# A change to a kernel

A Trainium2 kernel in raw Bass. Each change is traced through the code before it is run; then its result is given, and at the end why.

## The kernel

This version passes the check below. Parts that the changes do not touch are left out, as marked.

~~~python
from contextlib import ExitStack
import concourse.bass as bass
from concourse import mybir
F32 = mybir.dt.float32
U8 = mybir.dt.uint8
BF16 = mybir.dt.bfloat16
F16 = mybir.dt.float16
I32 = mybir.dt.int32
U32 = mybir.dt.uint32
ALU = mybir.AluOpType
ACT = mybir.ActivationFunctionType
P = 128
EPS = 1e-5
TOP_K_RATIO = 0.3
HEADS0 = 4
TOP_K_EXPERTS = 8
MASKED = -1e35
FLOOR = -1e30
REMOVED = -3e38
N_BANKS = 8
# ... lines 21 to 28 stand in the diff
LIST_AT = 13
PAIR_FACTOR = 1821
PAIR_SHIFT = 14
SUM_FROM = 88
def gated_layers_kernel(nc, x, ctx_in, mask_ss, mask_bs, g_xattn, g_ffn, wq0, wk0, gamma_raw, gate_up, down,
                        wq1, bq1, wk1, bk1, router_w, w_gate_up, w_down, out):
    B, S, D = x.shape
    C = ctx_in.shape[2]
    NT = B * S // P
    HB = S // P
    NE0, _, GU = gate_up.shape
    I0 = GU // 2
    KC = D // P
    IC = I0 // P
    T = B * S
    NE, I1 = 2 * w_down.shape[0], w_down.shape[1]
# ... lines 45 to 48 left out
    SIM_SCALE = 1.0 / (float(C // HEADS0) ** 0.5 * HEADS0)
    SCORE_SCALE = float(C) ** -0.5
    x_f = x.rearrange("b s d -> (b s) d").rearrange("(t p) d -> p t d", p=P)
    out_f = out.rearrange("b s d -> (b s) d").rearrange("(t p) d -> p t d", p=P)
    ctx_f = ctx_in.rearrange("b s d -> (b s) d").rearrange("(t p) d -> p t d", p=P)
    NR = PHASES * NE
    REGION = -(-(T // PHASES) // CAP) * CAP
    NP = NE // 2
    PAIRS = PHASES * NP
    UNITS = 2 * PAIRS
    HT = NT // PHASES
    MAX_OVER = T * TOP_K_EXPERTS // CAP + 1
    def pair_of_experts(p):
        return NP - 1 - p if p < NP else p - NP
# ... lines 63 to 76 stand in the diff
        def sem(name):
            return stack.enter_context(nc.semaphore(name))
        ident = sb("ident", [P, P])
        xs = sb("xs", [P, NT, D])
        ctx_rows = sb("ctx_rows", [P, NT, C])
        ctx_t = sb("ctx_t", [C, T])
        w_rows = sb("w_rows", [C, 4, C])
        w_t = sb("w_t", [C, 4, C])
        bias1 = sb("bias1", [C, 2])
        proj_rows = sb("proj_t", [P, 4, T])
        proj_t = proj_rows[0:C]
        sim = sb("sim", [P, NT, S])
        work = sb("work", [P, NT, S])
        top8 = sb("top8", [P, NT, ROUNDS, 8])
        adj = sb("adj", [P, NT, S])
        scores = sb("scores", [P, NT, S])
        x3 = scores
        mask_s8 = sb("mask_s8", [P, HB, S], U8)
        mask_b8 = sb("mask_b8", [P, B, S], U8)
        pen_s = sb("pen_s", [P, HB, S])
        pen_b = sb("pen_b", [P, B, S])
        pen = sb("pen", [P, NT, S])
# ... lines 99 to 111 left out
        base = sb("base", [P, NT, D])
        xn = sb("xn", [P, NT, D])
# ... lines 114 to 119 left out
        y0_t = sb("y0_t", [P, KC, T])
# ... lines 121 to 129 left out
        l_top = sb("l_top", [P, NT, TOP_K_EXPERTS])
# ... lines 131 to 137 left out
        before = sb("before", [P, P], BF16)
# ... lines 139 to 143 left out
        place8 = sb("place8", [P, NT, TOP_K_EXPERTS])
        place_at = sb("place_at", [P, NT, TOP_K_EXPERTS], U32)
        x_rows = sb("x_rows", [P, NT, D])
        empty_rows = sb("empty_rows", [P, 2 * D])
        pick_w = sb("pick_w", [P, NT, TOP_K_EXPERTS])
# ... lines 149 to 153 left out
        region_id = sb("region_id", [P, NR])
        over_y_row = sb("over_y_row", [P, NR])
        pick_over = sb("pick_over", [P, NT, TOP_K_EXPERTS])
        pick_pair = sb("pick_pair", [P, NT, TOP_K_EXPERTS])
        pick_slot = sb("pick_slot", [P, NT, TOP_K_EXPERTS])
        pick_int = sb("pick_int", [P, NT, TOP_K_EXPERTS], I32)
        gather_at = sb("gather_at", [P, NT, TOP_K_EXPERTS], U32)
        over_of = sb("over_of", [P, 8])
        over_of_i = sb("over_of_i", [P, 2], I32)
        over_diag = sb("over_diag", [P, 3, P])
        over_list = sb("over_list", [1, 3, P], I32)
        over_total = sb("over_total", [1, 4], I32)
# ... lines 166 to 180 stand in the diff
        x_slots = [x_home[0:CAP, n * 2 * D:(n + 1) * 2 * D].rearrange("p (h d) -> p h d", h=2) for n in range(X_RING)]
        y_home = down_w[:].rearrange("p e i d -> p (e i d)")
        y_slots = [y_home[0:CAP, n * 2 * D:(n + 1) * 2 * D].rearrange("p (h d) -> p h d", h=2) for n in range(Y_RING)]
        x_slots_t = flat(silu0)[:, 0:2 * KC * CAP].rearrange("p (n k c) -> p n k c", n=2, k=KC)
        silu1 = flat(up0)[0:I1, 0:2 * CAP].rearrange("p (n c) -> p n c", n=2)
        h1_t = flat(up0)[0:I1, 2 * CAP:4 * CAP].rearrange("p (n c) -> p n c", n=2)
        picked = h0_t[:].rearrange("p n i t -> p (n i t)").rearrange("p (k n) -> p k n", k=TOP_K_EXPERTS)
        gathered = flat(work).rearrange("p (n d) -> p n d", n=G_RING)
        over_home, cut = flat(xn_t), [0]
        def over_buffer(n):
            cut.append(cut[-1] + n)
            return over_home[:, cut[-2]:cut[-1]]
        over_x_row = over_buffer(D)[0:CAP]
        over_x_t = over_buffer(KC * CAP).rearrange("p (k c) -> p k c", k=KC)
        over_wgu = over_buffer(KC * 2 * I1).rearrange("p (k n) -> p k n", k=KC)
        over_wd = over_buffer(D)[0:I1]
        over_silu, over_h = over_buffer(CAP)[0:I1], over_buffer(CAP)[0:I1]
        over_y = over_buffer(D)[0:CAP]
        picked_part = over_buffer(TOP_K_EXPERTS * NE).rearrange("p (k n) -> p k n", k=TOP_K_EXPERTS)
# ... lines 200 to 202 left out
        bank_filled = sem("bank_filled")
# ... lines 204 to 215 left out
        ebias_ready, exp_ready, dead_ready = sem("ebias_ready"), sem("exp_ready"), sem("dead_ready")
        l_neg_ready, e_ready, rw_ready = sem("l_neg_ready"), sem("e_ready"), sem("rw_ready")
        consts_ready, rows_ready, rows_cleared = sem("consts_ready"), sem("rows_ready"), sem("rows_cleared")
        x3_ready, x_rows_ready = sem("x3_ready"), sem("x_rows_ready")
        chosen_ready, place_ready = sem("chosen_ready"), sem("place_ready")
        placed_a = [sem(f"placed_a{g}") for g in range(TOP_K_EXPERTS // 2)]
        placed_b = [sem(f"placed_b{b}") for b in range(B // 2)]
        x_landed = [sem(f"x_landed{n}") for n in range(X_RING)]
        w_landed = [sem(f"w_landed{n}") for n in range(W_RING)]
        y_landed = [sem(f"y_landed{n}") for n in range(Y_RING)]
        xt_filled, xt_copied, gu_filled = sem("xt_filled"), sem("xt_copied"), sem("gu_filled")
        silu1_ready, h_ready, y_filled, y_ready = sem("silu1_ready"), sem("h_ready"), sem("y_filled"), sem("y_ready")
        over_diag_ready, over_list_filled, over_ready = sem("over_diag_ready"), sem("over_list_filled"), sem("over_ready")
        over_x, over_w, over_landed = sem("over_x"), sem("over_w"), sem("over_landed")
# ... lines 230 to 232 left out
        y_cleared, gather_at_ready, summed = sem("y_cleared"), sem("gather_at_ready"), sem("summed")
# ... lines 234 to 243 left out
        F_SIM[0], F_SIM[1] = add_fill("sim", "dve"), add_fill("sim", "act")
        F_CTX[1] = add_fill("ctx", "act")
        F_PROJ[0, 1], F_PROJ[1, 1] = add_fill("q0", "act"), add_fill("k0", "act")
        F_SIM[2], F_SIM[3] = add_fill("sim", "act"), add_fill("sim", "act")
# ... lines 248 to 250 left out
        for b in range(B):
            F_SCORE[b] = add_fill("score", "act")
        F_ADJT, F_XNT, F_YT, F_XNT2, F_LOGIT = {}, {}, {}, {}, {}
# ... lines 254 to 270 left out
        F_YT[0], F_YT[1] = add_fill("yt", "dve"), add_fill("yt", "dve")
# ... lines 272 to 283 left out
        F_YT[2], F_YT[3] = add_fill("yt", "dve"), add_fill("yt", "dve")
# ... lines 285 to 299 left out
        def tiles_of(b):
            return range(0, NT) if b is None else range(b * HB, (b + 1) * HB)
        def span(b):
            return slice(tiles_of(b).start, tiles_of(b).stop)
        def xn_t_view(k, b, permuted):
            if permuted:
                return xn_t[:, k].rearrange("p (f e b g) -> p f e b g", f=2, e=NE0, b=B // 2)[:, b // 2, :, b % 2, :]
# ... lines 307 to 316 left out
        def load_over_entry(eng, n, j, most):
            return eng.value_load(over_list[0:1, n, bass.ds(j, 1)], min_val=0, max_val=most)
        OVER_XT, OVER_Y, OVER_GU = 6, 6, 7
        def pick_of(n):
            phase, m = n // (HT * TOP_K_EXPERTS), n % (HT * TOP_K_EXPERTS)
            return phase * HT + m % HT, (TOP_K_EXPERTS - 1 - m // HT)
        PICKS = NT * TOP_K_EXPERTS
        block = stack.enter_context(nc.Block())
        @block.sync
        def _(sp):
            sp.dma_start(ctx_rows[:], ctx_f).then_inc(ld["ctx"], 16)
# ... lines 328 to 331 left out
            sp.dma_start(xs[:], x_f).then_inc(ld["x"], 16)
            sp.dma_start(gates[:, 0:2], g_xattn.rearrange("(a n) -> a n", a=1).to_broadcast([P, 2])).then_inc(ld["gates"], 16)
            sp.dma_start(gates[:, 2:4], g_ffn.rearrange("(a n) -> a n", a=1).to_broadcast([P, 2])).then_inc(ld["gates"], 16)
            sp.dma_start(gates[:, 4:5], gamma_raw.to_broadcast([P, 1])).then_inc(ld["gates"], 16)
            sp.dma_start(mask_s8[:], mask_ss.rearrange("(h p) m -> p h m", p=P)).then_inc(ld["ms"], 16)
            sp.dma_start(mask_b8[:].rearrange("p b s -> p (b s)"), mask_bs.rearrange("(a b) s -> a (b s)", a=1).to_broadcast([P, B * S])).then_inc(ld["mb"], 16)
            for e in range(NE0):
                sp.dma_start(gu_w[:, e], gate_up[e].rearrange("(k p) n -> p k n", p=P)).then_inc(ld["gu"], 16)
            for e in range(NE0):
                sp.dma_start(down_w[:, e], down[e].rearrange("(k p) n -> p k n", p=P)).then_inc(ld["down"], 16)
            sp.dma_start(router[:], router_w.rearrange("(k p) n -> p k n", p=P)).then_inc(ld["router"], 16)
            sp.wait_ge(rows_ready, 1)
# ... lines 344 to 351 stand in the diff
                n, e = w_slot(p), pair_of_experts(p)
                if p >= W_RING:
# ... lines 354 to 366 stand in the diff
                             rows_dram[pair_row(p):pair_row(p) + 2 * CAP].rearrange("(p h) d -> p (h d)", h=2)).then_inc(x_landed[n], 16)
            def load_over_weights(pair, half):
                sp.dma_start(over_wgu.rearrange("p k n -> p (k n)"),
                             w_gate_up[bass.ds(pair, 1), :, bass.ds(half, 1)].rearrange("a p h n -> p (a h n)")).then_inc(over_w, 16)
                sp.dma_start(over_wd, w_down[bass.ds(pair, 1), :, bass.ds(half, 1)].rearrange("a p h d -> p (a h d)")).then_inc(over_w, 16)
            def load_over_rows(first):
                sp.dma_start(over_x_row, rows_dram[bass.ds(first, 2 * CAP)].rearrange("(p h) d -> p h d", h=2)[:, 0]).then_inc(over_x, 16)
            def run_over():
                total_over = load_over(sp)
                with sp.Fori(0, total_over) as j:
                    first_next = load_over_entry(sp, 0, j + 1, NR * REGION)
                    pair_next = load_over_entry(sp, 1, j + 1, NP - 1)
                    half_next = load_over_entry(sp, 2, j + 1, 1)
                    sp.wait_ge(over_xt_filled, j + 1)
                    load_over_rows(first_next)
# ... lines 382 to 417 stand in the diff
                sp.dma_start(out_f[:, t], x3[:, t]).then_inc(stored, 16)
            sp.wait_ge(stored, 16 * NT)
            sp.wait_ge(over_x, total_over * 16 + 16)
            sp.wait_ge(over_w, total_over * 32 + 32)
            sp.sem_inc(over_begun, 1)
        @block.gpsimd
        def _(pool):
            pool.memset(ident[:], 0.0).then_inc(ident_zero, 1)
            pool.wait_ge(ident_zero, 1)
            pool.affine_select(out=ident[:], in_=ident[:], compare_op=ALU.not_equal, fill=1.0, base=0,
                               pattern=[[-1, P]], channel_multiplier=1).then_inc(ident_ready, 1)
            pool.memset(empty_rows[:], 0.0).then_inc(rows_ready, 1)
# ... lines 430 to 433 left out
            pool.iota(row_id[:], [[0, 1]], base=0, channel_multiplier=1, allow_small_or_imprecise_dtypes=True).then_inc(consts_ready, 1)
            pool.memset(twos_b[:], 2.0).then_inc(consts_ready, 1)
            pool.iota(region_id[:], [[1, NR]], base=0, channel_multiplier=0, allow_small_or_imprecise_dtypes=True).then_inc(consts_ready, 1)
            for n in range(PHASES):
                for h in range(2):
                    pool.iota(first_row[:, n].rearrange("p (q h) -> p q h", h=2)[:, :, h], [[2 * REGION, NP]], base=1 + h + n * NE * REGION,
                              channel_multiplier=0, allow_small_or_imprecise_dtypes=True).then_inc(consts_ready, 1)
            pool.wait_ge(consts_ready, 10)
            pool.affine_select(out=before[:], in_=twos_b[:], compare_op=ALU.is_gt, fill=0.0, base=0,
# ... lines 443 to 446 left out
            pool.tensor_scalar(pen_b[:], mask_b8[:], MASKED, None, ALU.mult).then_inc(pen_step, 1)
            pool.wait_ge(pen_step, 3)
            for b in range(B):
                for h in range(HB):
                    pool.tensor_tensor(pen[:, b * HB + h], pen_s[:, h], pen_b[:, b], ALU.add).then_inc(pen_ready, 1)
# ... lines 452 to 457 left out
            def up_times_silu(half, experts):
                for e in experts:
                    q = half * NE0 + e
                    emptied(pool, F_UP[q])
                    if q >= 2:
                        pool.wait_ge(bank_filled, F_DOWN[q - 2] + 1)
# ... lines 464 to 468 left out
            pool.tensor_scalar(a_scale[:], rstd[:, 0], coef[:, 2:3], 1.0, ALU.mult, ALU.add).then_inc(ab_ready, 1)
# ... lines 470 to 480 left out
            def scatter(t, k, placed):
                pool.indirect_dma_start(rows_dram, bass.IndirectOffsetOnAxis(ap=place_at[:, t, k:k + 1], axis=0),
                                        x_rows[:, t, :], None).then_inc(placed, 16)
            def place_first_half(placed_from, placed_to):
                for n in range(placed_from, placed_to):
                    g, t, k = n // (2 * HT), n // 2 % HT, 2 * (n // (2 * HT)) + n % 2
                    if n < 2 * HT and n % (2 * HB) == 0:
                        pool.wait_ge(rows_cleared, 16)
                        pool.wait_ge(place_ready, n // (2 * HB) + 1)
                        pool.wait_ge(x_rows_ready, HB * (n // (2 * HB) + 1))
                    scatter(t, k, placed_a[g])
# ... lines 492 to 499 left out
            place_first_half(13, HT * TOP_K_EXPERTS)
            for b in (2, 3):
                pool.wait_ge(place_ready, b + 1)
                pool.wait_ge(x_rows_ready, HB * (b + 1))
                for t in tiles_of(b):
                    for k in range(TOP_K_EXPERTS):
                        scatter(t, k, placed_b[b - B // 2])
            def gather(n):
# ... lines 508 to 510 left out
                pool.indirect_dma_start(gathered[:, n % G_RING], None, y_dram[0:Y_MAIN + Y_OVER] if t < HT else y_dram,
                                        bass.IndirectOffsetOnAxis(ap=gather_at[:, t, k:k + 1], axis=0)).then_inc(gather_landed[n % G_RING], 16)
# ... lines 513 to 515 left out
            y_stored(NP - 1)
            total_over = load_over(pool)
            pool.wait_ge(over_landed, total_over * 16 + 1)
            pool.sem_inc(over_begun, 1)
            pool.wait_ge(dead_ready, B)
# ... lines 521 to 523 left out
            for n in range(PICKS // 2, PICKS):
                if n % (2 * HT) == 0:
                    y_stored(PAIRS - 4 + (n - PICKS // 2) // (2 * HT))
                gather(n)
        @block.tensor
        def _(pe):
# ... lines 530 to 533 left out
            def transpose_ctx(half):
                begin(F_CTX[half])
                for t in range(NT // 2):
                    last = pe.transpose(bank(F_CTX[half])[0:C, t * P:(t + 1) * P], ctx_rows[:, half * (NT // 2) + t, :], ident[:])
                last.then_inc(bank_filled, 1)
            def project(w, half):
                i = F_PROJ[w, half]
                begin(i)
                pe.matmul(bank(i)[0:C, :], w_t[:, w, :], ctx_t[:, half * HALF:(half + 1) * HALF], start=True, stop=True).then_inc(bank_filled, 1)
            def query_times_key(layer, fill, b):
                begin(fill[b])
                for h in range(HB):
                    t = b * HB + h
                    last = pe.matmul(bank(fill[b])[:, h * S:(h + 1) * S], proj_t[:, 2 * layer, t * P:(t + 1) * P],
                                     proj_t[:, 2 * layer + 1, b * S:(b + 1) * S], start=True, stop=True)
                last.then_inc(bank_filled, 1)
# ... lines 550 to 555 left out
            last.then_inc(bank_filled, 1)
# ... lines 557 to 573 left out
            for b in range(B):
                query_times_key(1, F_SCORE, b)
            def transpose_adj(b):
                i = F_ADJT[b]
                begin(i)
                pe.wait_ge(adj_ready, HB * (b + 1))
                for h in range(HB):
                    for m in range(HB):
                        last = pe.transpose(bank(i)[:, h * S + m * P:h * S + (m + 1) * P],
                                            adj[:, b * HB + m, h * P:(h + 1) * P], ident[:])
                last.then_inc(bank_filled, 1)
            def transpose_normed(fill, rows, ready, b):
                i = fill[b]
                begin(i)
                pe.wait_ge(ready, HB * (b + 1))
                for k in range(KC):
                    for h in range(HB):
                        last = pe.transpose(bank(i)[:, k * S + h * P:k * S + (h + 1) * P],
                                            rows[:, b * HB + h, k * P:(k + 1) * P], ident[:])
                last.then_inc(bank_filled, 1)
            def expert_down0(q):
# ... lines 595 to 601 left out
                last.then_inc(bank_filled, 1)
            def expert_gate_up0(q):
                half, e = q // NE0, q % NE0
                for part, fill in enumerate((F_GATE[q], F_UP[q])):
                    begin(fill)
                    for ic in range(IC):
                        for k in range(KC):
                            c = part * I0 + ic * P
                            last = pe.matmul(bank(fill)[:, ic * TE:(ic + 1) * TE], gu_w[:, e, k, c:c + P],
                                             xn_t[:, k, half * HALF + e * TE:half * HALF + (e + 1) * TE], start=k == 0, stop=k == KC - 1)
                    last.then_inc(bank_filled, 1)
            def transpose_y0(b):
                emptied(pe, F_DOWN[b // 2 * NE0 + NE0 - 1])
                i = F_YT[b]
                begin(i)
                for h in range(HB):
                    for k in range(KC):
                        t = b * HB + h
                        last = pe.transpose(bank(i)[:, h * D + k * P:h * D + (k + 1) * P],
                                            y0_t[:, k, t * P:(t + 1) * P], ident[:])
                last.then_inc(bank_filled, 1)
            def router_logits(b):
# ... lines 624 to 626 left out
                for h in range(HB):
                    t = b * HB + h
# ... lines 629 to 631 left out
                last.then_inc(bank_filled, 1)
            transpose_adj(0)
            transpose_adj(1)
            transpose_normed(F_XNT, xn, xn_ready, 0)
            transpose_normed(F_XNT, xn, xn_ready, 1)
# ... lines 637 to 646 left out
            transpose_normed(F_XNT, xn, xn_ready, 2)
# ... lines 648 to 650 left out
            transpose_normed(F_XNT, xn, xn_ready, 3)
# ... lines 652 to 656 left out
            transpose_normed(F_XNT2, x_rows, x_rows_ready, 0)
            transpose_normed(F_XNT2, x_rows, x_rows_ready, 1)
# ... lines 659 to 664 left out
            def rank_rows(b):
# ... lines 666 to 668 left out
                for h in range(HB):
                    t = b * HB + h
                    at = bank(i)[:, h * NE:(h + 1) * NE]
                    first = t // (NT // PHASES) * (NT // PHASES)
                    for n in range(first, t):
                        pe.matmul(at, twos_b[:], chosen[:, n, :], start=n == first, stop=False)
                    last = pe.matmul(at, before[:], chosen[:, t, :], start=t == first, stop=True)
                last.then_inc(bank_filled, 1)
# ... lines 677 to 681 left out
            transpose_normed(F_XNT2, x_rows, x_rows_ready, 2)
            router_logits(2)
            transpose_normed(F_XNT2, x_rows, x_rows_ready, 3)
# ... lines 685 to 692 left out
            last.then_inc(bank_filled, 1)
            emptied(pe, F_COUNT)
            emptied(pe, F_LOGIT[B - 1])
            def transpose_slots(u):
                p, h = u // 2, u % 2
                if h == 0:
                    pe.wait_ge(x_landed[p % X_RING], 16 * (p // X_RING + 1))
                need(pe, xt_copied, u - 1)
                for k in range(KC):
                    last = pe.transpose(psum[:, h, k * CAP:(k + 1) * CAP], x_slots[p % X_RING][:, h, k * P:(k + 1) * P],
                                        ident[0:CAP, 0:CAP])
                last.then_inc(xt_filled, 1)
            def gate_up1(u):
                p, h = u // 2, u % 2
                pe.wait_ge(xt_copied, u + 1)
                if h == 0:
                    pe.wait_ge(w_landed[w_slot(p)], 32 * w_round(p))
                need(pe, h_ready, u - 1)
                for part in range(2):
                    for k in range(KC):
                        last = pe.matmul(psum[0:I1, 2 + h, part * CAP:(part + 1) * CAP], wgu[w_slot(p)][:, h, k, part * I1:(part + 1) * I1],
                                         x_slots_t[:, h, k, :], start=k == 0, stop=k == KC - 1)
                last.then_inc(gu_filled, 1)
            def down1(u):
# ... lines 717 to 719 left out
                pe.matmul(psum[0:CAP, 4 + h, 0:D], h1_t[:, h], wd[w_slot(p)][:, h], start=True, stop=True).then_inc(y_filled, 1)
# ... lines 721 to 724 left out
            def run_over():
                total_over = load_over(pe)
                with pe.Fori(0, total_over) as j:
                    pe.wait_ge(over_x, j * 16 + 16)
                    pe.wait_ge(over_y_ready, j + 1)
                    pe.sem_inc(over_begun, 1)
                    for k in range(KC):
                        last = pe.transpose(psum[:, OVER_XT, k * CAP:(k + 1) * CAP], over_x_row[:, k * P:(k + 1) * P], ident[0:CAP, 0:CAP])
                    last.then_inc(over_xt_filled, 1)
                    pe.wait_ge(over_xt_copied, j + 1)
                    pe.wait_ge(over_w, j * 32 + 32)
                    pe.sem_inc(over_begun, 1)
                    for part in range(2):
                        for k in range(KC):
                            last = pe.matmul(psum[0:I1, OVER_GU, part * CAP:(part + 1) * CAP], over_wgu[:, k, part * I1:(part + 1) * I1],
                                             over_x_t[:, k, :], start=k == 0, stop=k == KC - 1)
                    last.then_inc(over_gu_filled, 1)
                    pe.wait_ge(over_h_ready, j + 1)
                    pe.sem_inc(over_begun, 1)
                    pe.matmul(psum[0:CAP, OVER_Y, KC * CAP:KC * CAP + D], over_h, over_wd, start=True, stop=True).then_inc(over_y_filled, 1)
            transpose_slots(0)
            transpose_slots(1)
            for u in range(UNITS):
                if u == LIST_AT:
                    list_over()
                if u == 2 * OVER_AFTER:
                    run_over()
# ... lines 752 to 758 left out
        def _(act):
            def filled(i):
                act.wait_ge(bank_filled, i + 1)
# ... lines 762 to 777 left out
            copy_scaled(sim, F_SIM, 1, SIM_SCALE)
# ... lines 779 to 781 left out
            copy_scaled(sim, F_SIM, 2, SIM_SCALE)
            copy_scaled(sim, F_SIM, 3, SIM_SCALE)
# ... lines 784 to 786 left out
            for b in range(B):
                emptied(act, F_SIM[b])
                act.activation(adj[:, span(b)], sim[:, span(b)], ACT.Sigmoid).then_inc(sig_ready, 1)
# ... lines 790 to 793 left out
            for b in range(B):
                copy_scaled(scores, F_SCORE, b, SCORE_SCALE)
            act.wait_ge(ab_ready, 2)
            for t in range(NT):
                act.activation(base[:, t], xs[:, t], ACT.Identity, bias=a_shift[:, t:t + 1], scale=a_scale[:, t:t + 1]).then_inc(base_ready, 1)
            def normalise(n, b):
                act.wait_ge(shift_ready, layernorm_count(n, b))
                for t in tiles_of(b):
                    dst, ready = (x_rows[:, t], x_rows_ready) if n == 3 else (xn[:, t], xn_ready)
                    act.activation(dst, xs[:, t], ACT.Identity, bias=shift[:, n, t:t + 1], scale=rstd[:, n, t:t + 1]).then_inc(ready, 1)
# ... lines 804 to 808 left out
            def evacuate_down(q):
                filled(F_DOWN[q])
                half, e = q // NE0, q % NE0
                for k in range(KC):
                    last = act.copy(y0_t[:, k, half * HALF:(half + 1) * HALF].rearrange("p (n e) -> p e n", e=NE0)[:, e],
# ... lines 814 to 822 left out
            def exp_scores(b):
                for t in tiles_of(b):
                    act.wait_ge(ebias_ready, t + 1)
                    act.activation(work[:, t], work[:, t], ACT.Exp, bias=exp_bias[:, t:t + 1], scale=rstd[:, 2, t:t + 1],
                                   accum_out=row_sum[:, t:t + 1]).then_inc(exp_ready, 1)
            def copy_logits(b):
                filled(F_LOGIT[b])
                act.copy(logits[:, span(b)].rearrange("p h n -> p (h n)"), bank(F_LOGIT[b])[:, 0:HB * NE]).then_inc(evac["act"], 1)
# ... lines 831 to 834 left out
            def finish_x3(b):
                act.wait_ge(dead_ready, b + 1)
                for t in tiles_of(b):
                    act.activation(x3[:, t], xs[:, t], ACT.Identity, bias=dead_nan[:, t:t + 1]).then_inc(x3_ready, 1)
# ... lines 839 to 887 left out
            def silu_gate(u):
                act.wait_ge(gu_filled, u + 1)
                need(act, h_ready, u - 1)
                act.activation(silu1[:, u % 2], psum[0:I1, 2 + u % 2, 0:CAP], ACT.Silu).then_inc(silu1_ready, 1)
# ... lines 892 to 896 left out
                act.copy(y_slots[p % Y_RING][:, h], psum[0:CAP, 4 + h, 0:D]).then_inc(y_ready, 1)
            def run_over():
                total_over = load_over(act)
                act.sem_inc(over_y_ready, 1)
                with act.Fori(0, total_over) as j:
                    act.wait_ge(over_gu_filled, j + 1)
                    act.activation(over_silu, psum[0:I1, OVER_GU, 0:CAP], ACT.Silu).then_inc(over_silu_ready, 1)
                    act.wait_ge(over_y_filled, j + 1)
                    act.wait_ge(over_landed, j * 16 + 1)
                    act.copy(over_y, psum[0:CAP, OVER_Y, KC * CAP:KC * CAP + D]).then_inc(over_y_ready, 1)
            def store_y(p):
# ... lines 908 to 924 stand in the diff
        def _(dve):
            steps = [0]
            def link(ins):
                steps[0] += 1
                ins.then_inc(dve_step, 1)
                dve.wait_ge(dve_step, steps[0])
            def filled(i):
                dve.wait_ge(bank_filled, i + 1)
            def statistics(n, b):
                tiles, both = tiles_of(b), span(b)
                for t in tiles:
                    last = dve.bn_stats(stats[:, t], xs[:, t])
# ... lines 937 to 941 left out
                dve.tensor_scalar(var_eps[:, n, both], mv[:, n, both, 1], EPS, None, ALU.add).then_inc(var_ready, 1)
# ... lines 943 to 947 left out
            dve.tensor_scalar(sim[:, 0:HB, :].rearrange("p h s -> p (h s)"), bank(F_SIM[0]), SIM_SCALE, None,
                              ALU.mult).then_inc(evac["dve"], 1)
            def keep_top(b):
                emptied(dve, F_SIM[b])
                tiles = range(b * HB, (b + 1) * HB)
                for r in range(ROUNDS):
                    for t in tiles:
                        if r:
                            dve.wait_ge(rest_ready, t % HB + 1 + HB * ((ROUNDS - 1) * b + r - 1))
                        dve.max(top8[:, t, r], (work if r else sim)[:, t]).then_inc(top8_ready, 1)
                    if r < ROUNDS - 1:
                        for t in tiles:
                            dve.wait_ge(top8_ready, t % HB + 1 + HB * (ROUNDS * b + r))
                            dve.match_replace(work[:, t], top8[:, t, r], (work if r else sim)[:, t], REMOVED).then_inc(rest_ready, 1)
                dve.wait_ge(top8_ready, HB * ROUNDS * (b + 1))
                dve.wait_ge(sig_ready, b + 1)
                for t in tiles:
                    kth = top8[:, t, (TOPK - 1) // 8, (TOPK - 1) % 8:(TOPK - 1) % 8 + 1]
                    dve.scalar_tensor_tensor(out=adj[:, t], in0=sim[:, t], scalar=kth, in1=adj[:, t], op0=ALU.is_ge,
# ... lines 967 to 974 left out
            def mix_adjacencies(b):
                two = span(b)
                filled(F_ADJT[b])
                dve.tensor_tensor(adj[:, two].rearrange("p h s -> p (h s)"), adj[:, two].rearrange("p h s -> p (h s)"),
                                  bank(F_ADJT[b]), ALU.add).then_inc(evac["dve"], 1)
                emptied(dve, F_ADJT[b])
                dve.wait_ge(base_ready, HB * (b + 1))
                link(dve.scalar_tensor_tensor(out=xs[:, two], in0=adj[:, two], scalar=coef[:, 1:2], in1=base[:, two],
                                              op0=ALU.mult, op1=ALU.add))
            def add_layer0(b):
                filled(F_YT[b])
                dve.scalar_tensor_tensor(out=xs[:, span(b)].rearrange("p h s -> p (h s)"), in0=bank(F_YT[b]),
                                         scalar=tg[:, 2:3], in1=xs[:, span(b)].rearrange("p h s -> p (h s)"),
                                         op0=ALU.mult, op1=ALU.add).then_inc(evac["dve"], 1)
                emptied(dve, F_YT[b])
            def masked_scores(b):
                tiles = tiles_of(b)
                dve.wait_ge(rstd_ready, layernorm_count(2, b))
                for t in tiles:
                    last = dve.scalar_tensor_tensor(out=work[:, t], in0=xs[:, t], scalar=mv[:, 2, t, 0:1], in1=scores[:, t],
                                                    op0=ALU.subtract, op1=ALU.mult)
                link(last)
                for t in tiles:
                    last = dve.tensor_tensor_reduce(out=work[:, t], in0=work[:, t], in1=pen[:, t], scale=1.0, scalar=FLOOR,
                                                    op0=ALU.add, op1=ALU.max, accum_out=row_max[:, t:t + 1])
                link(last)
                for t in tiles:
                    dve.scalar_tensor_tensor(out=exp_bias[:, t:t + 1], in0=row_max[:, t:t + 1], scalar=-1.0,
                                             in1=rstd[:, 2, t:t + 1], op0=ALU.mult, op1=ALU.mult).then_inc(ebias_ready, 1)
            def add_softmax(b):
# ... lines 1005 to 1012 left out
                for t in tiles:
                    last = dve.scalar_tensor_tensor(out=xs[:, t], in0=work[:, t], scalar=inv_sum[:, t:t + 1], in1=xs[:, t],
                                                    op0=ALU.mult, op1=ALU.add)
# ... lines 1016 to 1028 left out
            def place_rows(b):
# ... lines 1030 to 1033 left out
                dve.tensor_tensor(place[:, both], bank(F_RANK[b])[:, 0:HB * NE].rearrange("p (h e) -> p h e", h=HB),
                                  first_row[:, 1 - b // 2].rearrange("p (a e) -> p a e", a=1).to_broadcast([P, HB, NE]), ALU.add).then_inc(evac["dve"], 1)
# ... lines 1036 to 1040 left out
                dve.tensor_scalar(place_at[:, both], place8[:, both], -1.0, None, ALU.add).then_inc(place_ready, 1)
# ... lines 1042 to 1055 left out
            emptied(dve, F_SCORE[B - 1])
# ... lines 1057 to 1078 left out
            dve.tensor_scalar(n_over[:], bank(F_COUNT)[:, 0:NR], 1.0, -1.0, ALU.max, ALU.add).then_inc(evac["dve"], 1)
            emptied(dve, F_COUNT)
            def list_over(step):
# ... lines 1082 to 1085 left out
                elif step == 1:
                    link(dve.tensor_copy(n_over[:], n_over_i[:, 1]))
                    link(dve.tensor_scalar(n_over[:, 0:1], n_over[:, 0:1], 1.0, None, ALU.add))
                elif step == 2:
                    link(dve.tensor_tensor_scan(over_end[:], n_over[:], zeros[:], 0.0, ALU.add, ALU.add))
                elif step == 3:
                    dve.tensor_copy(over_total[0:1, 0:1], over_end[0:1, NR - 1:NR])
                    link(dve.tensor_scalar(list_scratch[:, 0], over_end[:], row_id[:], 0.0, ALU.is_le, ALU.add, accum_out=region))
                elif step == 4:
                    link(dve.scalar_tensor_tensor(out=list_scratch[:, 1], in0=over_end[:], scalar=row_id[:], in1=n_over[:],
                                                  op0=ALU.is_le, op1=ALU.mult, accum_out=chunk))
                    link(dve.tensor_scalar(region, region, float(NR - 1), None, ALU.min))
                elif step == 5:
                    link(dve.tensor_tensor(chunk, row_id[:], chunk, ALU.subtract))
                    link(dve.tensor_scalar(later, region, 0.0, None, ALU.is_gt))
                    link(dve.tensor_tensor(chunk, chunk, later, ALU.add))
# ... lines 1102 to 1106 left out
                elif step == 7:
                    link(dve.tensor_copy(pair, over_of_i[:, 1:2]))
                    link(dve.scalar_tensor_tensor(out=second, in0=pair, scalar=-2.0, in1=region, op0=ALU.mult, op1=ALU.add))
                    link(dve.scalar_tensor_tensor(out=chunk, in0=chunk, scalar=float(2 * CAP), in1=second, op0=ALU.mult, op1=ALU.add))
                elif step == 8:
                    link(dve.scalar_tensor_tensor(out=chunk, in0=pair, scalar=float(2 * REGION), in1=chunk, op0=ALU.mult, op1=ALU.add))
                    link(dve.tensor_scalar(later, pair, float(NP), -float(NP), ALU.is_ge, ALU.mult))
                    link(dve.tensor_tensor(pair, pair, later, ALU.add))
# ... lines 1115 to 1122 left out
                elif step == 10:
                    link(dve.tensor_tensor(over_y_row[:], over_end[:], n_over[:], ALU.subtract))
                    link(dve.tensor_scalar(over_y_row[:], over_y_row[:], float(CAP), -float(CAP), ALU.mult, ALU.add))
                elif step == 11:
                    link(dve.tensor_scalar(over_y_row[:, 0:1], over_y_row[:, 0:1], float(CAP), None, ALU.add))
            def router_weights(b, step):
# ... lines 1129 to 1139 left out
                else:
                    dve.tensor_tensor(rw[:, both], e_val[:, both], e_scale[:, both].rearrange("p (t a) -> p t a", a=1).to_broadcast([P, HB, NE]),
                                      ALU.mult).then_inc(rw_ready, 1)
            def find_picks(t, step):
                def of_picks(row):
                    return row.rearrange("p (a n) -> p a n", a=1).to_broadcast([P, TOP_K_EXPERTS, NE])
                if step == 0:
                    at = place8[:, t].rearrange("p (k a) -> p k a", a=1).to_broadcast([P, TOP_K_EXPERTS, NE])
# ... lines 1148 to 1150 left out
                elif step == 2:
                    link(dve.tensor_reduce(pick_w[:, t], picked_part, mybir.AxisListType.X, ALU.add))
                elif step == 3:
                    link(dve.tensor_tensor(picked_part, picked, of_picks(over_y_row[:, NE:NR] if t < HT else over_y_row[:, 0:NE]), ALU.mult))
                else:
                    link(dve.tensor_reduce(pick_over[:, t], picked_part, mybir.AxisListType.X, ALU.add))
            def find_y_rows(step):
                if step == 0:
                    link(dve.tensor_scalar(pick_int[:], place_at[:].bitcast(I32), 7, None, ALU.arith_shift_right))
                    link(dve.tensor_scalar(pick_int[:], pick_int[:], PAIR_FACTOR, None, ALU.mult))
                elif step == 1:
                    link(dve.tensor_scalar(pick_int[:], pick_int[:], PAIR_SHIFT, None, ALU.arith_shift_right))
                    link(dve.tensor_copy(pick_pair[:], pick_int[:]))
                elif step == 2:
                    link(dve.scalar_tensor_tensor(out=pick_slot[:], in0=pick_pair[:], scalar=-2.0 * REGION, in1=place8[:], op0=ALU.mult, op1=ALU.add))
                    link(dve.tensor_scalar(pick_int[:], pick_slot[:], -1.0, None, ALU.add))
                elif step == 3:
                    link(dve.tensor_scalar(pick_int[:], pick_int[:], 1, None, ALU.arith_shift_right))
# ... lines 1169 to 1178 stand in the diff
                    dve.tensor_tensor(gather_at[:], pick_pair[:], pick_over[:], ALU.add).then_inc(gather_at_ready, 1)
            def add_pick(n):
                t, k = pick_of(n)
                dve.wait_ge(gather_landed[n % G_RING], 16 * (n // G_RING + 1))
                need(dve, summed, n - HT + 1)
                dve.scalar_tensor_tensor(out=x3[:, t], in0=gathered[:, n % G_RING], scalar=pick_w[:, t, k:k + 1], in1=x3[:, t],
                                         op0=ALU.mult, op1=ALU.add).then_inc(summed, 1)
            LIST_FROM = 1
            WEIGHTS_FROM = LIST_FROM + 14
            FIND_FROM = WEIGHTS_FROM + 3 * B
            ROWS_FROM = FIND_FROM + 5 * NT
            dve.wait_ge(h0_ready, 2 * NE0)
            dve.wait_ge(x3_ready, NT)
            def copy_slots_t(u):
                dve.wait_ge(xt_filled, u + 1)
                need(dve, gu_filled, u - 1)
                dve.tensor_copy(x_slots_t[:, u % 2].rearrange("p k n -> p (k n)"), psum[:, u % 2, 0:KC * CAP]).then_inc(xt_copied, 1)
            def up_times_silu1(u):
                dve.wait_ge(silu1_ready, u + 1)
                need(dve, y_filled, u - 1)
                dve.tensor_tensor(h1_t[:, u % 2], silu1[:, u % 2], psum[0:I1, 2 + u % 2, CAP:2 * CAP], ALU.mult).then_inc(h_ready, 1)
            def run_over():
                total_over = load_over(dve)
                with dve.Fori(0, total_over) as j:
                    dve.wait_ge(over_xt_filled, j + 1)
                    dve.tensor_copy(over_x_t.rearrange("p k n -> p (k n)"), psum[:, OVER_XT, 0:KC * CAP]).then_inc(over_xt_copied, 1)
                    dve.wait_ge(over_silu_ready, j + 1)
                    dve.tensor_tensor(over_h, over_silu, psum[0:I1, OVER_GU, CAP:2 * CAP], ALU.mult).then_inc(over_h_ready, 1)
            copy_slots_t(0)
            copy_slots_t(1)
            for u in range(UNITS):
                if u == 2 * OVER_AFTER:
                    run_over()
# ... lines 1212 to 1229 left out
def kernel(**inputs):
# ... lines 1231 to 1236 left out
    for name in _INS:
# ... lines 1238 to 1241 left out
        args.append(nc.dram_tensor(f"in_{name}", a.shape, _mybir.dt.from_np(a.dtype), kind="ExternalInput").ap())
    gate_up = _np.concatenate([_np.asarray(inputs["L1_ffn_w_gate"]), _np.asarray(inputs["L1_ffn_w_up"])], axis=2)
    n_experts, d_model, d_both = gate_up.shape
# ... lines 1245 to 1247 left out
    down = down.reshape(n_experts // 2, 2, down.shape[1], d_model).transpose(0, 2, 1, 3)
    for name, a in (("L1_ffn_w_gate_up", gate_up), ("L1_ffn_w_down", down)):
        a = _np.ascontiguousarray(a)
        arrays[f"in_{name}"] = a
        args.append(nc.dram_tensor(f"in_{name}", a.shape, _mybir.dt.from_np(a.dtype), kind="ExternalInput").ap())
    x = arrays["in_x"]
    out = nc.dram_tensor("out_0", x.shape, _mybir.dt.from_np(x.dtype), kind="ExternalOutput").ap()
# ... lines 1255 to 1257 left out
~~~

## The check

Each version is built for the chip and then run in the instruction-level simulator with its race detector on. The run must end, and the outputs must be finite and agree with the reference within bounds. A version can fail by a data race, a semaphore race, a deadlock, NaN or inf, wrong values, a read of memory that it has not written, or a refusal by the build. The simulator fills memory that was never written with NaN and refuses most reads of bytes that still belong to an earlier tile.

## Change 1, to the kernel above

~~~diff
--- before.py
+++ after.py
@@ -21,8 +21,9 @@
 BANK = 512
 PHASES = 2
 CAP = 96
-W_RING = 16
+W_RING = 21
 X_RING = 8
+X_FIRST = 12
 Y_RING = 4
 G_RING = 8
 OVER_AFTER = 36
@@ -63,14 +64,14 @@
     def pair_row(p):
         return (pair_of_experts(p) + (NP if p < NP else 0)) * 2 * REGION
     def w_slot(p):
-        return p % W_RING if p < NP else W_RING - 1 - (p - NP) % W_RING
+        return (p if p < NP else NP - 1 - pair_of_experts(p)) % W_RING
     def w_round(p):
-        return p // W_RING + 1 if p < NP else NP // W_RING + (p - NP) // W_RING
+        return p // W_RING + 1 if p < NP else len(range(w_slot(p), NP, W_RING)) + (p - NP) // W_RING
     rows_dram = nc.dram_tensor("expert_rows", [NR * REGION + 2 * CAP, D], F32, kind="Internal").ap()
     Y_MAIN, Y_OVER = NP * 2 * CAP, (-(-(T * TOP_K_EXPERTS) // CAP // 2) * 2 + 2) * CAP
     y_dram = nc.dram_tensor("expert_y", [2 * Y_MAIN + Y_OVER, D], F32, kind="Internal").ap()
     def y_row(p):
-        return pair_of_experts(p) * 2 * CAP + (0 if p < NP else Y_MAIN + Y_OVER)
+        return Y_OVER + pair_of_experts(p) * 2 * CAP + (0 if p < NP else Y_MAIN)
     with ExitStack() as stack:
         def sb(name, shape, dt=F32):
             return stack.enter_context(nc.sbuf_tensor(name, shape, dt))
@@ -166,15 +167,17 @@
         def flat(home):
             return home[:].rearrange("p t s -> p (t s)")
         WG, WD = 2 * KC * 2 * I1, 2 * D
-        wgu_own = sb("wgu", [P, 1, 4 * WG])
-        homes = [flat(t) for t in (base, adj, sim, xn, pen, y0_t)]
-        wgu_at = [flat(wgu_own)[:, n * WG:(n + 1) * WG] for n in range(4)]
+        wgu_own = sb("wgu", [P, 1, 7 * WG])
+        wd_own = sb("wd", [P, 1, 3 * WD])
+        homes = [flat(t) for t in (base, adj, sim, xn, pen, y0_t, xs)]
+        wgu_at = [flat(wgu_own)[:, n * WG:(n + 1) * WG] for n in range(7)]
         for home in homes:
             wgu_at += [home[:, n * WG:(n + 1) * WG] for n in range(2)]
-        proj_flat, pen_b_flat = flat(proj_rows), flat(pen_b)
-        wd_at = [proj_flat[0:I1, n * WD:(n + 1) * WD] for n in range(8)]
-        wd_at += [home[0:I1, 2 * WG:2 * WG + WD] for home in homes[0:5]]
-        wd_at += [pen_b_flat[0:I1, 0:WD], homes[5][0:I1, 2 * WG:2 * WG + WD], pen_b_flat[0:I1, WD:2 * WD]]
+        proj_flat, pen_b_flat, wd_flat, ctx_flat = flat(proj_rows), flat(pen_b), flat(wd_own), flat(ctx_rows)
+        in_home = [home[0:I1, 2 * WG:2 * WG + WD] for home in homes]
+        wd_at = [proj_flat[0:I1, n * WD:(n + 1) * WD] for n in range(8)] + [wd_flat[0:I1, n * WD:(n + 1) * WD] for n in range(3)]
+        wd_at += [ctx_flat[0:I1, 0:WD], in_home[0], in_home[1], in_home[2]]
+        wd_at += [in_home[3], in_home[4], pen_b_flat[0:I1, 0:WD], in_home[5], pen_b_flat[0:I1, WD:2 * WD], in_home[6]]
         wgu = [w.rearrange("p (h k n) -> p h k n", h=2, k=KC) for w in wgu_at]
         wd = [w.rearrange("p (h d) -> p h d", h=2) for w in wd_at]
         x_home = gu_w[:].rearrange("p e k n -> p (e k n)")
@@ -344,8 +347,9 @@
             by_pair = rows_dram[0:NR * REGION].rearrange("(e r) d -> e (r d)", e=PAIRS)
             sp.dma_start(by_pair[:, 0:2 * CAP * D].rearrange("e (p n) -> p e n", p=CAP),
                          empty_rows[0:CAP].rearrange("p (a n) -> p a n", a=1).to_broadcast([CAP, PAIRS, 2 * D])).then_inc(rows_cleared, 16)
-            later_y = y_dram[Y_MAIN:].rearrange("(e p h) d -> p e (h d)", p=CAP, h=2)
-            sp.dma_start(later_y, empty_rows[0:CAP].rearrange("p (a n) -> p a n", a=1).to_broadcast(list(later_y.shape))).then_inc(y_cleared, 16)
+            def clear_y(first, last):
+                part = y_dram[first:last].rearrange("(e p h) d -> p e (h d)", p=CAP, h=2)
+                sp.dma_start(part, empty_rows[0:CAP].rearrange("p (a n) -> p a n", a=1).to_broadcast(list(part.shape))).then_inc(y_cleared, 16)
             def load_weights(p):
                 if NP <= p < NP + W_RING:
                     return
@@ -354,13 +358,10 @@
                     sp.wait_ge(y_filled, 2 * (p - W_RING) + 2)
                 sp.dma_start(wgu[n].rearrange("p h k n -> p (h k n)"), w_gate_up[e].rearrange("p h n -> p (h n)")).then_inc(w_landed[n], 16)
                 sp.dma_start(wd[n].rearrange("p h d -> p (h d)"), w_down[e].rearrange("p h d -> p (h d)")).then_inc(w_landed[n], 16)
-            def load_rows(p):
+            def load_first_rows(p):
                 n = p % X_RING
                 if p < TOP_K_EXPERTS // 2:
                     sp.wait_ge(placed_a[p], 16 * 2 * HT)
-                if p == NP:
-                    for placed in placed_b:
-                        sp.wait_ge(placed, 16 * HB * TOP_K_EXPERTS)
                 if p >= X_RING:
                     sp.wait_ge(xt_filled, 2 * (p - X_RING) + 2)
                 sp.dma_start(x_slots[n].rearrange("p h d -> p (h d)"),
@@ -382,36 +383,40 @@
                     sp.wait_ge(over_y_filled, j + 1)
                     load_over_weights(pair_next, half_next)
                     sp.wait_ge(over_y_ready, j + 2)
-                    sp.dma_start(y_dram[bass.ds(j * CAP + Y_MAIN, CAP)], over_y).then_inc(over_landed, 16)
+                    sp.dma_start(y_dram[bass.ds(j * CAP, CAP)], over_y).then_inc(over_landed, 16)
                 return total_over
             emptied(sp, F_SCORE[B - 1])
-            for p in range(4):
+            for p in range(7):
                 load_weights(p)
+            clear_y(0, Y_OVER)
+            clear_y(y_row(PAIRS - 3), y_row(PAIRS - 1) + 2 * CAP)
             sp.wait_ge(var_ready, layernorm_count(1, B - 1))
-            for p in range(4, 10):
+            for p in range(7, 13):
                 load_weights(p)
             sp.wait_ge(bank_filled, F_XNT[B - 1] + 1)
-            for p in range(10, 12):
-                load_weights(p)
-            sp.wait_ge(ebias_ready, NT)
-            sp.wait_ge(bank_filled, F_YT[B - 1] + 1)
-            for p in range(12, W_RING):
+            for p in range(13, 15):
                 load_weights(p)
             sp.wait_ge(bank_filled, F_UP[2 * NE0 - 1] + 1)
-            for p in range(X_RING):
-                load_rows(p)
-            for p in range(PAIRS):
-                if p == OVER_AFTER - 1:
-                    sp.wait_ge(y_cleared, 16)
-                    total_over = run_over()
-                if p + X_RING < PAIRS:
-                    load_rows(p + X_RING)
-                if p + X_RING == NP:
+            for p in range(X_FIRST):
+                load_first_rows(p)
+            sp.wait_ge(bank_filled, F_YT[B - 1] + 1)
+            sp.wait_ge(ebias_ready, NT)
+            for p in range(15, 19):
+                load_weights(p)
+            sp.wait_ge(x3_ready, NT)
+            sp.wait_ge(x_rows_ready, NT)
+            for p in range(19, W_RING):
+                load_weights(p)
+            for p in range(W_RING, PAIRS):
+                if p == NP:
+                    for placed in placed_b:
+                        sp.wait_ge(placed, 16 * HB * TOP_K_EXPERTS)
                     load_over_rows(0)
                     load_over_weights(0, 0)
                     sp.sem_inc(over_landed, 1)
-                if p + W_RING < PAIRS:
-                    load_weights(p + W_RING)
+                    sp.wait_ge(y_cleared, 32)
+                    total_over = run_over()
+                load_weights(p)
             for n in [HT * TOP_K_EXPERTS - HT + t for t in range(HT)] + [PICKS - HT + t for t in range(HT)]:
                 t = pick_of(n)[0]
                 sp.wait_ge(summed, n + 1)
@@ -908,17 +913,31 @@
                 n = p % Y_RING
                 act.wait_ge(y_ready, 2 * p + 2)
                 if p == NP:
-                    act.wait_ge(y_cleared, 16)
+                    act.wait_ge(y_cleared, 32)
                 act.dma_start(y_dram[y_row(p):y_row(p) + 2 * CAP].rearrange("(p h) d -> p (h d)", h=2),
                               y_slots[n].rearrange("p h d -> p (h d)")).then_inc(y_landed[n], 16)
+            def load_rows(p):
+                n = p % X_RING
+                if p == X_FIRST:
+                    for placed in placed_a:
+                        act.wait_ge(placed, 16 * 2 * HT)
+                if p == NP:
+                    for placed in placed_b:
+                        act.wait_ge(placed, 16 * HB * TOP_K_EXPERTS)
+                act.wait_ge(xt_filled, 2 * (p - X_RING) + 2)
+                act.dma_start(x_slots[n].rearrange("p h d -> p (h d)"),
+                              rows_dram[pair_row(p):pair_row(p) + 2 * CAP].rearrange("(p h) d -> p (h d)", h=2)).then_inc(x_landed[n], 16)
             for u in range(UNITS):
                 if u == 2 * OVER_AFTER:
                     run_over()
                 silu_gate(u)
                 if u:
                     copy_y(u - 1)
-                if u >= 3 and u % 2:
-                    store_y(u // 2 - 1)
+                if u % 2:
+                    if X_FIRST <= u // 2 + X_RING < PAIRS:
+                        load_rows(u // 2 + X_RING)
+                    if u >= 3:
+                        store_y(u // 2 - 1)
             copy_y(UNITS - 1)
             store_y(PAIRS - 1)
         @block.vector
@@ -1169,10 +1188,9 @@
                     link(dve.tensor_tensor(pick_over[:], pick_over[:], pick_int[:], ALU.add))
                 elif step == 4:
                     link(dve.scalar_tensor_tensor(out=pick_pair[:], in0=pick_pair[:], scalar=-2.0 * (REGION - CAP), in1=place8[:], op0=ALU.mult, op1=ALU.add))
-                    dve.tensor_scalar(pick_pair[:, 0:HT], pick_pair[:, 0:HT], -1.0 - Y_MAIN, None, ALU.add)
+                    dve.tensor_scalar(pick_pair[:, 0:HT], pick_pair[:, 0:HT], -1.0 - Y_MAIN + Y_OVER, None, ALU.add)
                     link(dve.tensor_scalar(pick_pair[:, HT:NT], pick_pair[:, HT:NT], -1.0 + Y_MAIN + Y_OVER, None, ALU.add))
                 elif step == 5:
-                    link(dve.tensor_scalar(pick_over[:], pick_over[:], float(Y_MAIN), None, ALU.add))
                     link(dve.tensor_tensor(pick_over[:], pick_over[:], pick_pair[:], ALU.subtract))
                 elif step == 6:
                     link(dve.scalar_tensor_tensor(out=pick_over[:], in0=pick_slot[:], scalar=2.0 * CAP, in1=pick_over[:], op0=ALU.is_gt, op1=ALU.mult))
~~~

### Trace

1. Hunks in order.
 - Constants: `W_RING` 16→21, new `X_FIRST = 12`.
 - `w_slot`, `w_round`, `y_row`: slot and round arithmetic, `y_dram` layout.
 - Homes: `wgu_own` 4→7 slots, new `wd_own`, and `xs` and `ctx_rows` as new homes.
 - SP: `clear_y` split in two, `load_first_rows`, weight order, over block moved to `p == NP`, over store to `y_dram[j * CAP]`.
 - ACT: `y_cleared` threshold 32, and `load_rows` for p ≥ 12.
 - DVE: constants in `find_y_rows` steps 4 and 5, one link removed.

2. Sizes. `PAIR_FACTOR` 1821 with shift 14, after a shift of 7, divides by 1152 = 2·REGION. So REGION = 576, which agrees with T = 1024. HT = 4, NT = 8, S = D = 256 and KC = 2 fit the `xs`/`base` and bank shapes. The old reuse needed `w_slot(NP) == w_slot(NP-1)`, so NP is a multiple of 16. NR = 2·NE, and `OVER_AFTER = 36` and LIST_AT fit NP = 32, PAIRS = 64, UNITS = 128.

3. Do the 21 slots carry the right weights? For p = 31 the slot is 10 and the round is 2. For p = 32, expert pair 0, the slot is (31−0)%21 = 10 and the round is `len(range(10, 32, 21))` = 2. It is the same data, so the skipped load is right. p = 52 is pair 20, slot 11, round 1, loaded at p = 11. The last loads before NP are p = 11..31, exactly pairs 20..0. p = 53 is slot 10, round 3, and its previous user is p = 32 = p − 21. p = 63 is slot 0, previous user 42. The wait `y_filled, 2 * (p - W_RING) + 2` names that user each time. Closed.

4. Are both lists 21 long and disjoint? `wgu_at` has 7 + 14 = 21. `wd_at` has 8 + 3 + 4 + 6 = 21. The wd slots are proj 0–7, own 8–10, ctx 11, base 12, adj 13, sim 14, xn 15, pen 16, pen_b 17 and 19, y0_t 18, xs 20. Each in-home tail starts at 2·WG, past both wgu parts. `ctx_flat[0:I1, 0:WD]` needs 8·C ≥ 512, so C ≥ 64. C is not printed as a number, so this stays a small residue.

5. Is each home free when loaded?
 - p = 0..6 use own and proj, after `emptied(sp, F_SCORE[B - 1])`, which follows the last query-times-key.
 - p = 7..12 use base, adj, sim for wgu and proj 7, own, ctx, base tail for wd. `var_ready` of norm 1 follows `mix_adjacencies`. `ctx_rows` is read only by `transpose_ctx`, earlier on PE than the scores. The Trainium skill's tensor engine page says matmuls complete in program order.
 - p = 13, 14 use xn, adj tail and sim tail, after F_XNT[3].
 - p = 15..18 use pen, xn tail, pen_b and y0_t, after F_YT[3] and `ebias_ready`, which follows the last `pen` read and so the pool's reads of `pen_b`.

6. The new home `xs` (p = 19, 20). Printed late readers are `finish_x3` (counted by `x3_ready`), `normalise(3, b)` (counted by `x_rows_ready`, each tile +1, total 8) and `bn_stats`, ahead of `normalise` through the shift chain. DVE updates of `xs` precede those statistics. Both waits, `x3_ready, NT` and `x_rows_ready, NT`, stand before these loads. `x3` is `scores`, a different buffer. Closed on the printed lines.

7. Can SP block itself? `load_first_rows(11)` waits `xt_filled` ≥ 8, so PE must transpose units 0..7. Those need weights of early pairs, already issued, and rows 0..3, also issued. Weights 15..20 are needed only from unit 30. No cycle. Rows are read after `placed_a[0..3]`, as before. `gu_w` is free after F_UP's last fill, and the dropped earlier F_YT wait guarded `y0_t`, not `gu_w`.

8. `x_landed` now has two issuing engines. ACT starts at u = 9 with `load_rows(12)`, slot 4, waiting `xt_filled` ≥ 10. PE transposed unit 8 only after `x_landed[4]` ≥ 16, so SP's increment for p = 4 is complete. p = 16 in slot 0 waits 18, after SP's p = 8 was consumed. No wait is met by mixed increments, and the slot's last read is covered. The general wait is u + 1, already met by `gu_filled` at that u. The last trip is u = 111 for p = 63; each of p = 12..63 is loaded once.

9. At u = 49 ACT waits for all `placed_b` before row pair 32. Could the pool scatters need ACT units? They wait on `place_ready` and `x_rows_ready` 8; the ranks precede F_COUNT, which PE waits for before unit 0. The scatters precede any `y_stored`. No cycle.

10. SP's over block at p = 32 follows `load_weights(31)`, so `y_filled` ≥ 22. It then sits in `run_over` until PE reaches unit 72. Is anything from SP needed in between? Pairs 32..52 have resident weights and ACT now loads rows. The first new load is p = 53, needed at unit 106. PE, ACT and DVE all enter at u = 72. `over_x`, `over_w` and `over_landed` keep their counts. The overlay on `xn_t` is free long before, and `placed_b` is waited before `load_over_rows(0)`. No hang.

11. `y_dram` layout. Rows are over 0..8447 (Y_OVER = 88·96), then phase one, then phase two. For t < HT, `place8 - 1` minus pair·960 gives Y_MAIN + e·192 + s; adding −Y_MAIN + Y_OVER gives the new `y_row`. For t ≥ HT, + Y_MAIN + Y_OVER matches. Over rows start at 0, so dropping `float(Y_MAIN)` is right, and the over store uses `j * CAP`. The gather slice `0:Y_MAIN + Y_OVER` still holds over plus phase one.

12. The removed link: does `pick_over - pick_pair` read a late `pick_pair[:, 0:HT]`? That write is unlinked, but the linked write of the other half follows it on DVE, whose queue is strict FIFO, and its completion is waited. `pick_over` was linked earlier. Closed.

13. Clears. 8448 = 44·192 and the second part is 3·192, so both rearranges divide. `rows_ready` precedes. Two DMAs share `y_cleared`, but every wait is for the total of 32, which no subset can meet. Over stores and ACT's p ≥ 32 stores follow it. Are pairs 32..60 now read before being written? The second-half gathers begin after `y_stored(PAIRS - 4)` = pair 60, and 61..63 are cleared. The body of `y_stored` is left out; the phase-one gathers already need it to cover all earlier pairs, since phase one was never cleared. The first-half gathers wait `over_landed` total·16 + 1, and the total is at least one by `n_over[:, 0:1] + 1`, so they follow the clear.

14. Space: growth is 3·WG + 3·WD floats. The home bound 2·WG + WD ≤ 2048 gives WG ≤ 768, so at most 15,360 bytes per partition. The complete total cannot be formed from the printed lines. The queue change is legal: the DMA page allows HWDGE from SP and ACT.

15. Weighing. No fault was found. The riskiest new access is the weight load into `xs`, closed by `x3_ready` and `x_rows_ready` at NT; next is the partial clear, closed by `y_stored(PAIRS - 4)`. Residual risks are the unseen space total, C, and hidden readers. The forecast is a pass.

Verdict before the run: it passes the check (chance of passing: 84 in 100).

### Result

The version passed the check. It also gave the right result on a Trainium2 chip.

## Why change 1 passed

A near version failed with a data race:

~~~text
RaceCondition: Single-core race (core 0)
READ(expert_rows) without proper synchronization with prior op WRITE(expert_rows) that updates placed_a2 to 16, but this READ only waited on placed_a2 >= 0. Both are SDMA packets (numbered per (queue, engine) ring, over the whole run, in the order their producers registered them): prior is packet #16 on SWDGE queue 0 (qPoolDynamic) engine 4; current is packets on HWDGE queue of Activation (qActDynamicHW) engines 0,1,2,3,4,5,6,7,8,9,10,11,12,13,14,15 (#0 on engine 0): different DMA queues, and nothing but a waited semaphore orders packets across queues. Remedy: wait the earlier DMA's semaphore  [cut]
[cut]
~~~

From that version to this one:

~~~diff
--- before.py
+++ after.py
@@ -24,4 +24,5 @@
 W_RING = 21
 X_RING = 8
+X_FIRST = 12
 Y_RING = 4
 G_RING = 8
@@ -359,8 +360,11 @@
                 sp.dma_start(wd[n].rearrange("p h d -> p (h d)"), w_down[e].rearrange("p h d -> p (h d)")).then_inc(w_landed[n], 16)
             def load_first_rows(p):
+                n = p % X_RING
                 if p < TOP_K_EXPERTS // 2:
                     sp.wait_ge(placed_a[p], 16 * 2 * HT)
-                sp.dma_start(x_slots[p].rearrange("p h d -> p (h d)"),
-                             rows_dram[pair_row(p):pair_row(p) + 2 * CAP].rearrange("(p h) d -> p (h d)", h=2)).then_inc(x_landed[p], 16)
+                if p >= X_RING:
+                    sp.wait_ge(xt_filled, 2 * (p - X_RING) + 2)
+                sp.dma_start(x_slots[n].rearrange("p h d -> p (h d)"),
+                             rows_dram[pair_row(p):pair_row(p) + 2 * CAP].rearrange("(p h) d -> p (h d)", h=2)).then_inc(x_landed[n], 16)
             def load_over_weights(pair, half):
                 sp.dma_start(over_wgu.rearrange("p k n -> p (k n)"),
@@ -394,5 +398,5 @@
                 load_weights(p)
             sp.wait_ge(bank_filled, F_UP[2 * NE0 - 1] + 1)
-            for p in range(X_RING):
+            for p in range(X_FIRST):
                 load_first_rows(p)
             sp.wait_ge(bank_filled, F_YT[B - 1] + 1)
@@ -915,4 +919,7 @@
             def load_rows(p):
                 n = p % X_RING
+                if p == X_FIRST:
+                    for placed in placed_a:
+                        act.wait_ge(placed, 16 * 2 * HT)
                 if p == NP:
                     for placed in placed_b:
@@ -928,5 +935,5 @@
                     copy_y(u - 1)
                 if u % 2:
-                    if u // 2 + X_RING < PAIRS:
+                    if X_FIRST <= u // 2 + X_RING < PAIRS:
                         load_rows(u // 2 + X_RING)
                     if u >= 3:
~~~

The riskiest move is that ACT now reads `expert_rows`. The pool's scatters write those rows under `placed_a`, but in the first phase SP waits for one `placed_a[p]` per pair 0 to 3. By pair 3 SP has waited for all four, so its loads of pairs 4 to 11 are ordered after every first-phase scatter.

ACT inherits none of this directly. In the near version its first load is pair 8, at u = 1, behind `xt_filled` ≥ 2. That proves only that PE consumed pair 0, which SP loaded after `placed_a[0]`. The message fits: packet #0 on the Activation queue reads `expert_rows` with `placed_a2 >= 0` against a scatter that raises it to 16. Pair 8 is likely the load, since it is the first on that queue.

Here SP loads up to `X_FIRST`, and at pair 12 ACT runs `for placed in placed_a: act.wait_ge(placed, 16 * 2 * HT)`, that is 128 on each of the four. The later ACT loads follow that wait, and pair 32 adds `placed_b`. The rule comes from the message: only a waited semaphore orders packets across queues. The Trainium skill's DMA page agrees that nothing orders DMAs across the 16 engines without a completion semaphore.

The trace in hindsight. The pass was reached without testing the deciding place. Step 8 checked ACT's new loads for `x_landed` and slot reuse, but not for `placed_a`; step 9 checked only `placed_b`. Step 7 is false where it says "Rows are read after `placed_a[0..3]`": SP reads pair 0 after `placed_a[0]` alone, pair 1 after two of them, and only pair 3 onward after all four. Those early SP reads are unchanged and raced in neither version, but they are why a wait such as `xt_filled` ≥ 2, met by pair 0, does not carry `placed_a2`, the semaphore that the near version's message names. The riskiest access was named as `xs` in step 15, though its waits do hold. The other numbers recount correctly. Step 13 rested on the left-out body of `y_stored`, step 4 on the unprinted C and step 14 on an unformed space total; the build and the clean run settle these for this shape.

To carry over. When DRAM reads move to another issuing queue, check that before each read the new engine waits on every semaphore of the writers of the rows it reads, or inherits all of them; a slot-free wait such as `xt_filled` may carry only part of them.
